# Spreading the first one-hot table's ids across partitions by a ones matmul instead of a broadcast DMA, with the warm-up matmuls split around it

A Trainium2 kernel in raw Bass, reviewed for correctness before it was run.

## The reference

~~~python
import numpy as np
import jax
import jax.numpy as jnp
def _softmax(x, axis=-1):
    return jax.nn.softmax(x, axis=axis)
def _gelu(x):
    return jax.nn.gelu(x, approximate=True)
def _silu(x):
    return jax.nn.silu(x)
def _sigmoid(x):
    return jax.nn.sigmoid(x)
def _layernorm(x, axis=-1, eps=1e-05):
    m = jnp.mean(x, axis=axis, keepdims=True)
    v = jnp.var(x, axis=axis, keepdims=True)
    return (x - m) / jnp.sqrt(v + eps)
def _scatter_add(tgt, idx, src, axis=0):
    return tgt.at[idx].add(src)
def _segment_sum(src, seg, n):
    return jax.ops.segment_sum(src, seg, n)
kernel_name = 'mk_dlrm_tower_d1_rec_r8_eea472'
def setup_inputs(seed: int=0):
    np.random.seed(seed)
    _w = jnp.asarray
    def _rec_inputs():
        import jax
        import jax.numpy as jnp
        _tk = jax.random.key(seed)
        ids = jnp.stack([jax.random.randint(jax.random.fold_in(_tk, 200 + f), (512,), 0, v, jnp.int32) for f, v in enumerate([125000, 1000, 1000, 1000, 1250, 1000, 12500, 1000, 12500, 1250, 1250, 1250, 12500, 12500, 12500, 12500, 1000, 1250, 1000, 1000, 1000, 12500, 1000, 12500, 1250, 1250])], axis=1)
        tbl_0 = 0.05 * jax.random.normal(jax.random.fold_in(_tk, 500 + 0), (125000, 128), jnp.float32)
        tbl_1 = 0.05 * jax.random.normal(jax.random.fold_in(_tk, 500 + 1), (1000, 128), jnp.float32)
        tbl_2 = 0.05 * jax.random.normal(jax.random.fold_in(_tk, 500 + 2), (1000, 128), jnp.float32)
        tbl_3 = 0.05 * jax.random.normal(jax.random.fold_in(_tk, 500 + 3), (1000, 128), jnp.float32)
        tbl_4 = 0.05 * jax.random.normal(jax.random.fold_in(_tk, 500 + 4), (1250, 128), jnp.float32)
        tbl_5 = 0.05 * jax.random.normal(jax.random.fold_in(_tk, 500 + 5), (1000, 128), jnp.float32)
        tbl_6 = 0.05 * jax.random.normal(jax.random.fold_in(_tk, 500 + 6), (12500, 128), jnp.float32)
        tbl_7 = 0.05 * jax.random.normal(jax.random.fold_in(_tk, 500 + 7), (1000, 128), jnp.float32)
        tbl_8 = 0.05 * jax.random.normal(jax.random.fold_in(_tk, 500 + 8), (12500, 128), jnp.float32)
        tbl_9 = 0.05 * jax.random.normal(jax.random.fold_in(_tk, 500 + 9), (1250, 128), jnp.float32)
        tbl_10 = 0.05 * jax.random.normal(jax.random.fold_in(_tk, 500 + 10), (1250, 128), jnp.float32)
        tbl_11 = 0.05 * jax.random.normal(jax.random.fold_in(_tk, 500 + 11), (1250, 128), jnp.float32)
        tbl_12 = 0.05 * jax.random.normal(jax.random.fold_in(_tk, 500 + 12), (12500, 128), jnp.float32)
        tbl_13 = 0.05 * jax.random.normal(jax.random.fold_in(_tk, 500 + 13), (12500, 128), jnp.float32)
        tbl_14 = 0.05 * jax.random.normal(jax.random.fold_in(_tk, 500 + 14), (12500, 128), jnp.float32)
        tbl_15 = 0.05 * jax.random.normal(jax.random.fold_in(_tk, 500 + 15), (12500, 128), jnp.float32)
        tbl_16 = 0.05 * jax.random.normal(jax.random.fold_in(_tk, 500 + 16), (1000, 128), jnp.float32)
        tbl_17 = 0.05 * jax.random.normal(jax.random.fold_in(_tk, 500 + 17), (1250, 128), jnp.float32)
        tbl_18 = 0.05 * jax.random.normal(jax.random.fold_in(_tk, 500 + 18), (1000, 128), jnp.float32)
        tbl_19 = 0.05 * jax.random.normal(jax.random.fold_in(_tk, 500 + 19), (1000, 128), jnp.float32)
        tbl_20 = 0.05 * jax.random.normal(jax.random.fold_in(_tk, 500 + 20), (1000, 128), jnp.float32)
        tbl_21 = 0.05 * jax.random.normal(jax.random.fold_in(_tk, 500 + 21), (12500, 128), jnp.float32)
        tbl_22 = 0.05 * jax.random.normal(jax.random.fold_in(_tk, 500 + 22), (1000, 128), jnp.float32)
        tbl_23 = 0.05 * jax.random.normal(jax.random.fold_in(_tk, 500 + 23), (12500, 128), jnp.float32)
        tbl_24 = 0.05 * jax.random.normal(jax.random.fold_in(_tk, 500 + 24), (1250, 128), jnp.float32)
        tbl_25 = 0.05 * jax.random.normal(jax.random.fold_in(_tk, 500 + 25), (1250, 128), jnp.float32)
        _rk = jax.random.fold_in(_tk, 7)
        r_bottom_output = -0.000520686 + 1.00062 * jax.random.normal(jax.random.fold_in(_rk, 101), (512, 128), jnp.float32)
        W_top1 = 0.0456912 * jax.random.normal(jax.random.fold_in(_tk, 801), (479, 512), jnp.float32)
        W_top2 = 0.0441942 * jax.random.normal(jax.random.fold_in(_tk, 802), (512, 256), jnp.float32)
        W_top3 = 0.0625 * jax.random.normal(jax.random.fold_in(_tk, 803), (256, 1), jnp.float32)
        b_top1 = jnp.zeros((512,), jnp.float32)
        b_top2 = jnp.zeros((256,), jnp.float32)
        return (r_bottom_output, ids, tbl_0, tbl_1, tbl_2, tbl_3, tbl_4, tbl_5, tbl_6, tbl_7, tbl_8, tbl_9, tbl_10, tbl_11, tbl_12, tbl_13, tbl_14, tbl_15, tbl_16, tbl_17, tbl_18, tbl_19, tbl_20, tbl_21, tbl_22, tbl_23, tbl_24, tbl_25, W_top1, b_top1, W_top2, b_top2, W_top3)
    r_bottom_output, ids, tbl_0, tbl_1, tbl_2, tbl_3, tbl_4, tbl_5, tbl_6, tbl_7, tbl_8, tbl_9, tbl_10, tbl_11, tbl_12, tbl_13, tbl_14, tbl_15, tbl_16, tbl_17, tbl_18, tbl_19, tbl_20, tbl_21, tbl_22, tbl_23, tbl_24, tbl_25, W_top1, b_top1, W_top2, b_top2, W_top3 = _rec_inputs()
    def _L0_rec_setup():
        import jax, jax.numpy as jnp
        import numpy as np
        NUM_FEATURES = 27
        _TRIU_I, _TRIU_J = np.triu_indices(NUM_FEATURES, k=1)
        key = jax.random.key(seed)
        k1, k2 = jax.random.split(key)
        bottom_output = jax.random.normal(k1, (2048, 128), dtype=jnp.float32)
        embeddings = jax.random.normal(k2, (2048, 26, 128), dtype=jnp.float32)
        return {'bottom_output': bottom_output, 'embeddings': embeddings}
    _L0_rec_all = _L0_rec_setup()
    _L0_rec_in = {k: v for k, v in _L0_rec_all.items() if k in ()}
    del _L0_rec_all
    return {'r_bottom_output': r_bottom_output, 'ids': ids, 'tbl_0': tbl_0, 'tbl_1': tbl_1, 'tbl_2': tbl_2, 'tbl_3': tbl_3, 'tbl_4': tbl_4, 'tbl_5': tbl_5, 'tbl_6': tbl_6, 'tbl_7': tbl_7, 'tbl_8': tbl_8, 'tbl_9': tbl_9, 'tbl_10': tbl_10, 'tbl_11': tbl_11, 'tbl_12': tbl_12, 'tbl_13': tbl_13, 'tbl_14': tbl_14, 'tbl_15': tbl_15, 'tbl_16': tbl_16, 'tbl_17': tbl_17, 'tbl_18': tbl_18, 'tbl_19': tbl_19, 'tbl_20': tbl_20, 'tbl_21': tbl_21, 'tbl_22': tbl_22, 'tbl_23': tbl_23, 'tbl_24': tbl_24, 'tbl_25': tbl_25, 'W_top1': W_top1, 'b_top1': b_top1, 'W_top2': W_top2, 'b_top2': b_top2, 'W_top3': W_top3}
def reference(r_bottom_output, ids, tbl_0, tbl_1, tbl_2, tbl_3, tbl_4, tbl_5, tbl_6, tbl_7, tbl_8, tbl_9, tbl_10, tbl_11, tbl_12, tbl_13, tbl_14, tbl_15, tbl_16, tbl_17, tbl_18, tbl_19, tbl_20, tbl_21, tbl_22, tbl_23, tbl_24, tbl_25, W_top1, b_top1, W_top2, b_top2, W_top3):
    import jax
    import jax.numpy as jnp
    def _L0_rec_ref(bottom_output, embeddings):
        import jax, jax.numpy as jnp
        import numpy as np
        NUM_FEATURES = 27
        _TRIU_I, _TRIU_J = np.triu_indices(NUM_FEATURES, k=1)
        all_emb = jnp.concatenate([bottom_output[:, None, :], embeddings], axis=1)
        gram = jnp.einsum('bfd,bgd->bfg', all_emb, all_emb)
        return gram[:, _TRIU_I, _TRIU_J]
    e = jnp.stack([tbl_0[ids[:, 0]], tbl_1[ids[:, 1]], tbl_2[ids[:, 2]], tbl_3[ids[:, 3]], tbl_4[ids[:, 4]], tbl_5[ids[:, 5]], tbl_6[ids[:, 6]], tbl_7[ids[:, 7]], tbl_8[ids[:, 8]], tbl_9[ids[:, 9]], tbl_10[ids[:, 10]], tbl_11[ids[:, 11]], tbl_12[ids[:, 12]], tbl_13[ids[:, 13]], tbl_14[ids[:, 14]], tbl_15[ids[:, 15]], tbl_16[ids[:, 16]], tbl_17[ids[:, 17]], tbl_18[ids[:, 18]], tbl_19[ids[:, 19]], tbl_20[ids[:, 20]], tbl_21[ids[:, 21]], tbl_22[ids[:, 22]], tbl_23[ids[:, 23]], tbl_24[ids[:, 24]], tbl_25[ids[:, 25]]], axis=1)
    z = _L0_rec_ref(r_bottom_output, e)
    z = z.reshape(z.shape[0], -1)
    h = jnp.concatenate([z, r_bottom_output], axis=1)
    h = jnp.maximum(h @ W_top1 + b_top1, 0.0)
    h = jnp.maximum(h @ W_top2 + b_top2, 0.0)
    y = h @ W_top3
    return y
_drawn_inputs = setup_inputs
def setup_inputs(seed=0):
    import zlib
    import numpy as np
    out = dict(_drawn_inputs(seed))
    spreads = {'b_top1': (0.0, 0.1), 'b_top2': (0.0, 0.1)}
    factors = {}
    for name, (base, spread) in spreads.items():
        noise = np.random.default_rng([zlib.crc32(name.encode()), seed]).standard_normal(out[name].shape)
        drawn = base * np.exp(spread * noise) if base else spread * noise
        out[name] = jnp.asarray(drawn.astype(out[name].dtype))
    for name, factor in factors.items():
        out[name] = (out[name] * factor).astype(out[name].dtype)
    return out
~~~

## The kernel before

This version passed the check below.

~~~python
import concourse.bass as bass
from concourse import mybir
from contextlib import ExitStack
P = 128
B = 512
T = B // P
D = 128
NF = 27
FP = 32
NJ = 4
Q = P // NJ
HALF = NF // 2 + 1
NBLK = 3
H1, H2 = 512, 256
C1, C2 = H1 // P, H2 // P
ONEHOT = [1, 2, 3, 5, 7, 16, 18, 19, 20, 22, 24]
GATHER = [f for f in range(26) if f not in ONEHOT]
NO = len(ONEHOT)
NG = len(GATHER)
CUT = NBLK * 4
TURN_SLOTS = [*range(1, CUT), *range(HALF, HALF + NG + 1 - CUT)]
HOT_SLOTS = [CUT, CUT + 1, NF - 2, NF - 1, *range(HALF + NG + 1 - CUT, NF - 2)]
SLOTS = [0] + [None] * (NF - 1)
for _n, _s in enumerate(TURN_SLOTS):
    SLOTS[_s] = GATHER[_n] + 1
for _n, _s in enumerate(HOT_SLOTS):
    SLOTS[_s] = ONEHOT[_n] + 1
ROWS = [*range(NF), CUT, CUT + 1, NF - 1, NF - 1, CUT + 1]
PAIR_ROWS = {0: [(CUT, 2, (0, 1)), (NF, 2, (0, 1)), (NF + 4, 1, (1,))], 1: [(NF - 2, 2, (0, 1)), (NF + 2, 2, (1, 1))]}
COPIES = {1: (0, 0), 2: (0, 1), 3: (1, 0), 4: (0, 2), 6: (1, 1)}
OP = 125
ORS = [8] * 10 + [10]
OR = max(ORS)
HALF_OF = [r // 2 for r in ORS]
BEFORE = [sum(ORS[:i]) for i in range(NO + 1)]
NPAIRS = (NO + 1) // 2
TB = 4
_cuts = [0, TB, 2 * TB, CUT - 1, NG - 1, NG]
BATCHES = list(zip(_cuts[:-1], _cuts[1:]))
NBT = len(BATCHES)
PACE = {4 + 3 * n: ("hot", n) for n in range(1, NO + 1)}
PACE.update({39: ("gram", 1), 41: ("gram", 2), 43: ("gram", 3), 45: ("gram", 4), 47: ("l1", 1), 49: ("l1", 2),
             51: ("l2", 1), 53: ("gram", 5), 55: ("l1", 3), 57: ("gram", 6), 58: ("l1", 4)})
NBANK = 2
NTBL = 3
NHOT = 3
HR = 8
NPAIR = 3
WARM = 17
GH = 16
NH = Q // GH
GB = GH // 2
GW = HALF
def steps():
    hot = [("hot", i) for i in range(NO)]
    turn = [[("turn", t, n) for n in range(NBT)] for t in range(T)]
    gram = [[("gram", t, h) for h in range(NH)] for t in range(T)]
    l1 = [[("l1", t, g) for g in range(2)] for t in range(T)]
    l2 = [[("l2", t, m) for m in range(C2)] for t in range(T)]
    merge, l3 = ([(layer, t) for t in range(T)] for layer in ("merge", "l3"))
    early = turn[0] + turn[1]
    out = hot[:3]
    for n, x in enumerate(hot[3:]):
        out += early[n:n + 1] + [x]
    out += early[NO - 3:]
    out += [gram[0][0], turn[2][0], gram[0][1], merge[0], gram[1][0], turn[2][1], turn[2][2], gram[1][1]]
    out += [l1[0][0], turn[2][3], turn[2][4], l1[0][1], merge[1], ("bottom", 1), gram[2][0], *l2[0]]
    out += [l1[1][0], l3[0], turn[3][0], gram[2][1], l1[1][1], merge[2], turn[3][1], ("bottom", 2), *l2[1], turn[3][2]]
    out += [l1[2][0], l3[1], turn[3][3], ("column", 2, 2), turn[3][4], l1[2][1]]
    return out + [*gram[3], merge[3], ("bottom", 3), ("rest", T - 1), *l2[2], ("last", T - 1), l3[2], *l2[3], l3[3]]
STEPS = steps()
L1_ENDS = [("l1", t, 1) for t in range(T - 1)] + [("last", T - 1)]
TURNS = [x for x in STEPS if x[0] == "turn"]
TAKERS = ["dve" if x[1:] == (T - 1, 3) else "act" for x in TURNS]
def column(s, row):
    if row < NF:
        c = s if s < row < s + HALF else s + HALF
        return c if c != row else None
    if row < NF + 3:
        return s if ROWS[row] == NF - 1 else s + HALF
    if s == 0:
        return CUT
    return CUT + 1 if s == 1 and ROWS[row] == NF - 1 else None
def pair_place():
    places = []
    for a in range(4):
        for b in range(NBLK):
            for row in range(FP):
                c = column(4 * b + a, row)
                if c is not None:
                    i, j = sorted((SLOTS[ROWS[row]], SLOTS[c]))
                    places.append((FP * a + row, b, i * NF - i * (i + 1) // 2 + j - i - 1))
    return places
def tower(nc, bottom, ids, ids_t, tbls, hot_tbls, w1p, w1b, w2, small, out):
    fp32, fp32r, bf16, i32 = (mybir.dt.float32, mybir.dt.float32r, mybir.dt.bfloat16, mybir.dt.int32)
    ALU = mybir.AluOpType
    ACT = mybir.ActivationFunctionType
    ctx = ExitStack()
    with ctx:
        def sb(name, shape, dt=fp32):
            return ctx.enter_context(nc.sbuf_tensor(name, shape, dt))
        def ps(name, shape):
            return ctx.enter_context(nc.psum_tensor(name, shape, fp32))
        def sem(name):
            return ctx.enter_context(nc.semaphore(name))
        ident = sb("ident", [P, P])
        ids_sb = sb("ids_sb", [P, T, 26], i32)
        emb = sb("emb", [P, 2, NG, D])
        bot_sb = sb("bot_sb", [P, T, P])
        embT = sb("embT", [P, T, Q, NJ, FP])
        z_sb = sb("z_sb", [P, 2, 2, NBLK + 1, NJ, Q])
        place_i = sb("place_i", [P, NBLK + 1, NJ, Q], i32)
        far = sb("far", [P, NBLK, NJ, Q])
        row_no = sb("row_no", [P, NJ, Q])
        main_row = sb("main_row", [P, 1])
        other = sb("other", [P, NBLK, NJ, Q], i32)
        corner = sb("corner", [P, NJ, Q], i32)
        w1p_sb = sb("w1p_sb", [P, NBLK, H1])
        w1b_sb = sb("w1b_sb", [P, H1])
        w2_sb = sb("w2_sb", [P, C1, H2])
        small_sb = sb("small_sb", [P, C1 + 2 * C2])
        b1_sb = small_sb[:, 0:C1]
        b2_sb = small_sb[:, C1:C1 + C2]
        w3_sb = small_sb[:, C1 + C2:]
        h1_sb = sb("h1_sb", [P, C1, P])
        h2_sb = sb("h2_sb", [P, C2, P])
        y_sb = sb("y_sb", [P, T])
        warm_sb = sb("warm_sb", [P, B], bf16)
        row_i = sb("row_i", [P, 2, OR], i32)
        row_f = sb("row_f", [P, 2, OR])
        tbl_sb = sb("tbl_sb", [P, (NTBL - 1) * HR + OR, D])
        upper_sb = sb("upper_sb", [P, HR + OR, D], fp32r)
        lower_sb = sb("lower_sb", [P, HR + OR, D], fp32r)
        ids_bc = sb("ids_bc", [P, NTBL, 2, B], i32)
        hot = sb("hot", [P, (NHOT - 1) * HR + OR, B], fp32r)
        turn_ps = [ps(f"turn_ps{i}", [P, TB * P]) for i in range(NBANK)]
        gram_ps = [ps(f"gram_ps{h}", [P, 2, B]) for h in range(NH)]
        mlp_ps = ps("mlp_ps", [P, 2, B])
        pair_ps = [*gram_ps, mlp_ps]
        h1_pair = [mlp_ps[:, c // 2, c % 2 * P:(c % 2 + 1) * P] for c in range(C1)]
        h1_last = [mlp_ps[:, 0, 0:P], turn_ps[0][:, 0:P], turn_ps[1][:, 0:P], gram_ps[0][:, 0, 0:P]]
        h2_pair = [mlp_ps[:, 1, m * P:(m + 1) * P] for m in range(C2)]
        h2_last = [mlp_ps[:, m, 0:P] for m in range(C2)]
        y_ps = mlp_ps[:, 1, 3 * P:3 * P + 1]
        y_last = turn_ps[0][:, P:P + 1]
        ids_in = sem("ids_in")
        bottom_in = sem("bottom_in")
        bottom_out = sem("bottom_out")
        w1_in, w2_in, small_in = sem("w1_in"), sem("w2_in"), sem("small_in")
        tbl_in = [sem(f"tbl_in{i}") for i in range(NTBL)]
        first_in = sem("first_in")
        idbc_in = [sem(f"idbc_in{i}") for i in range(NTBL)]
        gathered = [[sem(f"gathered{t}_{n}") for n in range(NBT)] for t in range(T)]
        const_set = sem("const_set")
        ident_zero = sem("ident_zero")
        place_set = sem("place_set")
        row_ready = sem("row_ready")
        less_ready = sem("less_ready")
        upper_ready = sem("upper_ready")
        lower_ready = sem("lower_ready")
        hot_ready = sem("hot_ready")
        warm_ready = sem("warm_ready")
        place_ready = sem("place_ready")
        other_ready = sem("other_ready")
        merged = sem("merged")
        z_rest_ready = sem("z_rest_ready")
        z0_ready = sem("z0_ready")
        turn_done = sem("turn_done")
        hot_done = sem("hot_done")
        hot_out = [sem(f"hot_out{n}") for n in range(NPAIR)]
        turn_out = {"act": sem("turn_out_act"), "dve": sem("turn_out_dve")}
        gram_done = sem("gram_done")
        gram_out = {"act": sem("gram_out_act"), "dve": sem("gram_out_dve")}
        l1_done, l2_done, l3_done = sem("l1_done"), sem("l2_done"), sem("l3_done")
        h1_ready = {"act": sem("h1_act"), "dve": sem("h1_dve")}
        h2_ready = {"act": sem("h2_act"), "dve": sem("h2_dve")}
        y_out = sem("y_out")
        stored = sem("stored")
        block = ctx.enter_context(nc.Block())
        def wait_copied(eng, bank, whole=True):
            n = len(range(bank, NPAIRS, NPAIR))
            eng.wait_ge(hot_out[bank], n + (whole and (NPAIRS - 1) % NPAIR == bank))
        def block_of(i, places, r):
            return (i - NO) % places * HR + r
        def blocks(i, places, r, n):
            first = block_of(i, places, r)
            return slice(first, first + n)
        def wait_turned(eng, u):
            e = TAKERS[u]
            eng.wait_ge(turn_out[e], sum(TAKERS[v] == e for v in range(u + 1)))
        def wait_features(eng, t):
            last = TURNS.index(("turn", t, NBT - 1))
            for e in ("act", "dve"):
                n = sum(TAKERS[v] == e for v in range(last + 1))
                if n:
                    eng.wait_ge(turn_out[e], n)
            if t == 0:
                for bank in range(NPAIR):
                    wait_copied(eng, bank, whole=False)
                eng.wait_ge(bottom_out, 1)
        def take_turn(eng, copy, x):
            u = TURNS.index(x)
            s0, s1 = BATCHES[x[2]]
            eng.wait_ge(turn_done, u + 1)
            src = turn_ps[u % NBANK][:, 0:(s1 - s0) * P].rearrange("p (s j q) -> p j q s", s=s1 - s0, j=NJ)
            first = TURN_SLOTS[s0]
            dst = embT[:, x[1], :, :, first:first + s1 - s0].rearrange("p q j s -> p j q s")
            copy(dst, src).then_inc(turn_out[TAKERS[u]], 1)
        def take_gram(eng, copy, t, h, quadrants, who):
            eng.wait_ge(gram_done, t * NH + h + 1)
            if h == 0 and t >= 2:
                eng.wait_ge(l1_done, 2 * (t - 1))
            for j in quadrants:
                for a in range(4):
                    nb = NBLK + (a < 2)
                    own = gram_ps[h][FP * j:FP * (j + 1), :, j % 2 * 2 * GW + a:]
                    own = bass.AP(own.tensor, own.offset, [own.ap[0], [GW, 2], [4, nb], [B, 2], [4 * GW, GB]])
                    dst = z_sb[FP * a:FP * (a + 1), t % 2, :, 0:nb, j, h * GH:(h + 1) * GH]
                    last = copy(dst.rearrange("p w b (k q) -> p w b k q", k=2), own)
            last.then_inc(gram_out[who], 1)
        def merge(dve, t):
            for e in ("act", "dve"):
                dve.wait_ge(gram_out[e], NH * (t + 1))
            part = z_sb[:, t % 2]
            nc.vector.copy_predicated(part[:, 0, 1:NBLK], other[:, 1:NBLK], part[:, 1, 1:NBLK])\
                .then_inc(z_rest_ready, 1)
            nc.vector.copy_predicated(part[:, 0, 0], other[:, 0], part[:, 1, 0]).then_inc(merged, 1)
            dve.wait_ge(merged, t + 1)
            nc.vector.copy_predicated(part[0:2 * FP, 0, 0], corner[0:2 * FP], part[0:2 * FP, 0, NBLK])\
                .then_inc(z0_ready, 1)
        def place_masks(dve):
            dve.wait_ge(place_set, 1)
            for a in range(4):
                quad = slice(FP * a, FP * (a + 1))
                nc.vector.tensor_scalar(far[quad], place_i[quad, 0:NBLK], float(-FP * a - a - HALF // 2), None,
                                        ALU.add).then_inc(place_ready, 1)
                nc.vector.tensor_scalar(row_no[quad], place_i[quad, 0], float(-FP * a), None, ALU.add)\
                    .then_inc(place_ready, 1)
            dve.wait_ge(place_ready, 8)
            nc.vector.tensor_tensor(far[:], far[:], far[:], ALU.mult).then_inc(place_ready, 1)
            nc.vector.tensor_scalar(main_row[:], row_no[:, 0, 0:1], NF + 1.5, None, ALU.is_lt).then_inc(place_ready, 1)
            nc.vector.tensor_scalar(corner[:], row_no[:], NF + 2.5, None, ALU.is_gt)
            dve.wait_ge(place_ready, 10)
            nc.vector.tensor_scalar(other[:], far[:], float((HALF // 2 - 1) ** 2) + 0.5, main_row[:, 0:1],
                                    ALU.is_gt, ALU.mult).then_inc(other_ready, 1)
            dve.wait_ge(other_ready, 1)
        def relu(eng, who, out, src, bias):
            if who == "act":
                return nc.scalar.activation(out, src, ACT.Relu, bias=bias)
            return nc.vector.tensor_scalar(out, src, bias, 0.0, ALU.add, ALU.max)
        def h1_place(t):
            return h1_pair if t < T - 1 else h1_last
        def y_place(t):
            return y_ps if t < T - 1 else y_last
        def h1_taker(t, c):
            return ("act", "dve")[c // 2 if t < T - 1 else c % 2]
        def layer1_out(eng, who, t):
            if t == 0:
                eng.wait_ge(small_in, 16)
            for c in range(C1):
                if h1_taker(t, c) == who:
                    eng.wait_ge(l1_done, 2 * t + (c // 2 if t < T - 1 else c) + 1)
                    relu(eng, who, h1_sb[:, c, :], h1_place(t)[c], b1_sb[:, c:c + 1]).then_inc(h1_ready[who], 1)
        def layer2_out(eng, who, t):
            place = h2_pair if t < T - 1 else h2_last
            for m in range(C2):
                if who == ("act" if t < T - 1 or m == 0 else "dve"):
                    eng.wait_ge(l2_done, t + 1 if t < T - 1 else t + m + 1)
                    relu(eng, who, h2_sb[:, m, :], place[m], b2_sb[:, m:m + 1]).then_inc(h2_ready[who], 1)
        @block.sync
        def _(sp):
            def load_rows(i, r0, r1, table, landed):
                sp.dma_start(tbl_sb[:, blocks(i, NTBL, r0, r1 - r0), :], table[:, r0:r1, :]).then_inc(landed, 16)
            def load_table(i):
                a = i % NTBL
                if i >= NTBL:
                    sp.wait_ge(lower_ready, 2 * (i - NTBL + 1))
                sp.dma_start(ids_bc[:, a, 0, :], ids_t[i:i + 1, :].to_broadcast([P, B])).then_inc(idbc_in[a], 16)
                table = hot_tbls[:, BEFORE[i]:BEFORE[i + 1], :]
                if i == 0:
                    load_rows(i, 0, HALF_OF[0], table, first_in)
                    load_rows(i, HALF_OF[0], ORS[0], table, tbl_in[a])
                else:
                    load_rows(i, 0, ORS[i], table, tbl_in[a])
            sp.dma_start(ids_sb[:], ids.rearrange("(p t) f -> p t f", p=P)).then_inc(ids_in, 16)
            load_table(0)
            load_table(1)
            for i in range(2, 5):
                load_table(i)
            sp.dma_start(bot_sb[:], bottom.rearrange("d (t n) -> d t n", t=T)).then_inc(bottom_in, 16)
            for i in range(5, NO):
                load_table(i)
            sp.dma_start(w1p_sb[:], w1p).then_inc(w1_in, 16)
            sp.dma_start(w1b_sb[:], w1b).then_inc(w1_in, 16)
            sp.dma_start(w2_sb[:], w2.rearrange("(k p) n -> p k n", p=P)).then_inc(w2_in, 16)
            sp.dma_start(small_sb[:], small).then_inc(small_in, 16)
            sp.wait_ge(y_out, T)
            sp.dma_start(out.rearrange("(p t) o -> p (t o)", t=T), y_sb[:]).then_inc(stored, 16)
            sp.wait_ge(stored, 16)
        @block.gpsimd
        def _(pool):
            pool.memset(ident[:], 0.0).then_inc(ident_zero, 1)
            pool.iota(row_i[:, 0], pattern=[[1, OR]], base=0, channel_multiplier=ORS[0]).then_inc(const_set, 1)
            pool.iota(row_i[:, 1], pattern=[[1, OR]], base=0, channel_multiplier=OR).then_inc(const_set, 1)
            pool.iota(place_i[:], pattern=[[-4, NBLK + 1], [0, NJ], [0, Q]], base=0,
                      channel_multiplier=1).then_inc(place_set, 1)
            pool.wait_ge(ident_zero, 1)
            pool.affine_select(out=ident[:], in_=ident[:], compare_op=ALU.not_equal, fill=1.0, base=0,
                               pattern=[[-1, P]], channel_multiplier=1).then_inc(const_set, 1)
            pool.wait_ge(ids_in, 16)
            for t in range(T):
                for n, (s0, s1) in enumerate(BATCHES):
                    if t >= 2:
                        pool.wait_ge(turn_done, TURNS.index(("turn", t - 2, n)) + 1)
                    for s in range(s0, s1):
                        f = GATHER[s]
                        if t * NG + s in PACE:
                            stage, n_done = PACE[t * NG + s]
                            pool.wait_ge({"hot": hot_done, "gram": gram_done, "l1": l1_done, "l2": l2_done}[stage],
                                         n_done)
                        pool.indirect_dma_start(emb[:, t % 2, s, :], None, tbls[f],
                                                bass.IndirectOffsetOnAxis(ids_sb[:, t, f:f + 1], 0))\
                            .then_inc(gathered[t][n], 16)
        @block.scalar
        def _(act):
            def less_one(i):
                a = i % NTBL
                act.wait_ge(idbc_in[a], 16 * (i // NTBL + 1))
                if i >= NTBL:
                    act.wait_ge(hot_ready, BEFORE[i - NTBL + 1])
                nc.scalar.activation(ids_bc[0:OP, a, 1, :], ids_bc[0:OP, a, 0, :], ACT.Copy, bias=-1.0)\
                    .then_inc(less_ready, 1)
            def upper_part(i, halves=(0, 1)):
                b, a = i % 2, i % NTBL
                if i >= 2:
                    act.wait_ge(hot_done, i - 1)
                    act.wait_ge(lower_ready, 2 * (i - 1))
                n = HALF_OF[i]
                for r in [n * h for h in halves]:
                    if i == 0 and r == 0:
                        act.wait_ge(first_in, 16)
                    else:
                        act.wait_ge(tbl_in[a], 16 * (i // NTBL + 1))
                    nc.scalar.copy(upper_sb[0:OP, blocks(i, 2, r, n)], tbl_sb[0:OP, blocks(i, NTBL, r, n)])\
                        .then_inc(upper_ready, 1)
            def pair_out(k, part):
                act.wait_ge(hot_done, min(2 * k + 2, NO))
                pair = pair_ps[k % NPAIR]
                own = [(HOT_SLOTS[2 * k], 2, (0, 1)) if 2 * k + 1 < NO else (HOT_SLOTS[2 * k], 1, (0,))]
                rows = PAIR_ROWS.get(k, own)
                row, n, of = rows[part]
                for tiles in ([slice(0, T)] if k < NPAIRS - 1 else [slice(0, 1), slice(1, T)]):
                    nt = tiles.stop - tiles.start
                    if n == 1 or of[0] == of[1]:
                        src = pair[:, of[0]:of[0] + 1].to_broadcast([P, n, B]) if n > 1 else pair[:, of[0]:of[0] + 1]
                    else:
                        src = pair[:]
                    last = nc.scalar.copy(
                        embT[:, tiles, :, :, row:row + n].rearrange("p t q j s -> p t j q s"),
                        src[:, :, tiles.start * P:tiles.stop * P].rearrange("p s (t j q) -> p t j q s", t=nt, j=NJ))
                    if part == len(rows) - 1:
                        last.then_inc(hot_out[k % NPAIR], 1)
            upper_part(0, halves=(0,))
            less_one(0)
            upper_part(0, halves=(1,))
            less_one(1)
            for x in STEPS:
                if x[0] == "hot" and x[1] + 1 < NO:
                    upper_part(x[1] + 1)
                if x[0] == "hot":
                    i = x[1]
                    if i + 2 < NO:
                        less_one(i + 2)
                    if i in COPIES:
                        pair_out(*COPIES[i])
                    elif i % 2 == 1 or i == NO - 1:
                        pair_out(i // 2, 0)
                    if i == 8:
                        act.wait_ge(bottom_in, 16)
                        nc.scalar.copy(embT[:, :, :, :, 0].rearrange("p t q j -> p t j q"),
                                       bot_sb[:].rearrange("p t (j q) -> p t j q", j=NJ)).then_inc(bottom_out, 1)
                elif x[0] == "turn" and TAKERS[TURNS.index(x)] == "act":
                    take_turn(act, nc.scalar.copy, x)
                elif x[0] == "gram":
                    take_gram(act, nc.scalar.copy, x[1], x[2], (2, 3), "act")
                elif x in L1_ENDS:
                    layer1_out(act, "act", x[1])
                elif x[0] == "l2" and x[2] == C2 - 1:
                    layer2_out(act, "act", x[1])
                elif x[0] == "l3":
                    t = x[1]
                    act.wait_ge(l3_done, t + 1)
                    nc.scalar.copy(y_sb[:, t:t + 1], y_place(t)).then_inc(y_out, 1)
        @block.vector
        def _(dve):
            nc.vector.memset(warm_sb[:], 0.0).then_inc(warm_ready, 1)
            dve.wait_ge(const_set, 2)
            nc.vector.tensor_copy(row_f[:], row_i[:]).then_inc(row_ready, 1)
            dve.wait_ge(row_ready, 1)
            for i in range(NO):
                b, a = i % 2, i % NTBL
                dve.wait_ge(idbc_in[a], 16 * (i // NTBL + 1))
                if i >= NHOT:
                    dve.wait_ge(hot_done, i - NHOT + 1)
                rows = row_f[:, int(ORS[i] == OR)]
                single = HALF_OF[0] if i == 0 else 0
                for r in range(single):
                    nc.vector.tensor_scalar(hot[0:OP, block_of(i, NHOT, r), :], ids_bc[0:OP, a, 0, :], rows[0:OP, r:r + 1],
                                            None, ALU.is_equal).then_inc(hot_ready, 1)
                dve.wait_ge(less_ready, i + 1)
                for r in range(single, ORS[i], 2):
                    nc.vector.tensor_scalar(hot[0:OP, blocks(i, NHOT, r, 2), :], ids_bc[0:OP, a, :, :],
                                            rows[0:OP, r:r + 1], None, ALU.is_equal).then_inc(hot_ready, 2)
                if i >= 2:
                    dve.wait_ge(hot_done, i - 1)
                dve.wait_ge(upper_ready, 2 * (i + 1))
                step = HALF_OF[i] if i < 2 else ORS[i]
                for r in range(0, ORS[i], step):
                    nc.vector.tensor_tensor(lower_sb[0:OP, blocks(i, 2, r, step)],
                                            tbl_sb[0:OP, blocks(i, NTBL, r, step)],
                                            upper_sb[0:OP, blocks(i, 2, r, step)].bitcast(fp32),
                                            ALU.subtract).then_inc(lower_ready, step // HALF_OF[i])
            place_masks(dve)
            for x in STEPS:
                if x[0] == "turn" and TAKERS[TURNS.index(x)] == "dve":
                    take_turn(dve, nc.vector.tensor_copy, x)
                elif x[0] == "gram":
                    t = x[1]
                    h = x[2]
                    take_gram(dve, nc.vector.tensor_copy, t, h, (0, 1), "dve")
                elif x[0] == "merge":
                    merge(dve, x[1])
                elif x in L1_ENDS:
                    layer1_out(dve, "dve", x[1])
                elif x[0] == "l2" and x[2] == C2 - 1:
                    layer2_out(dve, "dve", x[1])
        @block.tensor
        def _(pe):
            pe.wait_ge(warm_ready, 1)
            for _ in range(WARM):
                nc.tensor.matmul(turn_ps[0][:], warm_sb[:, 0:P], warm_sb[:], start=True, stop=True)
            def hot_table(i):
                b, bank = i % 2, pair_ps[i // 2 % NPAIR][:, i % 2]
                if i // 2 >= NPAIR:
                    pe.wait_ge(hot_out[i // 2 % NPAIR], i // 2 // NPAIR)
                n = HALF_OF[i]
                for r in range(ORS[i]):
                    if r % n == 0:
                        pe.wait_ge(upper_ready, 2 * i + r // n + 1)
                    pe.wait_ge(hot_ready, BEFORE[i] + r + 1)
                    nc.tensor.matmul(bank, upper_sb[0:OP, block_of(i, 2, r), :], hot[0:OP, block_of(i, NHOT, r), :],
                                     start=(r == 0), stop=False)
                for r in range(ORS[i]):
                    if r % n == 0:
                        pe.wait_ge(lower_ready, 2 * i + r // n + 1)
                    last = nc.tensor.matmul(bank, lower_sb[0:OP, block_of(i, 2, r), :], hot[0:OP, block_of(i, NHOT, r), :],
                                            start=False, stop=(r == ORS[i] - 1))
                last.then_inc(hot_done, 1)
            def transposes(t, n):
                s0, s1 = BATCHES[n]
                u = TURNS.index(("turn", t, n))
                if n == 0 and t == 0:
                    pe.wait_ge(const_set, 3)
                pe.wait_ge(gathered[t][n], 16 * (s1 - s0))
                if u >= NBANK:
                    wait_turned(pe, u - NBANK)
                for s in range(s0, s1):
                    last = nc.tensor.transpose(turn_ps[u % NBANK][:, (s - s0) * P:(s - s0 + 1) * P],
                                               emb[:, t % 2, s, :], ident[:])
                last.then_inc(turn_done, 1)
            def gram(t, h):
                if h == 0:
                    wait_features(pe, t)
                if t == 0 and h == 1:
                    wait_copied(pe, 1)
                if t == 1 and h == 0:
                    wait_copied(pe, (NPAIRS - 1) % NPAIR)
                if t > 0:
                    for who in ("act", "dve"):
                        pe.wait_ge(gram_out[who], (t - 1) * NH + h + 1)
                for q in range(GH):
                    for j in range(0, NJ, 2):
                        own = embT[:, t, h * GH + q, j:j + 2, :]
                        windows = bass.AP(own.tensor, own.offset, [own.ap[0], [FP, 2], [HALF, 2], [1, GW]])
                        out = gram_ps[h][FP * j:FP * (j + 2), q // GB, q % GB * 4 * GW:(q % GB + 1) * 4 * GW]
                        last = nc.tensor.matmul(out, own.rearrange("p j s -> p (j s)"), windows,
                                                start=True, stop=True)
                last.then_inc(gram_done, 1)
            def bottom(t, c):
                nc.tensor.matmul(h1_place(t)[c], w1b_sb[:, c * P:(c + 1) * P], bot_sb[:, t],
                                 start=True, stop=False)
            def first_bottom(t):
                if t == 0:
                    pe.wait_ge(w1_in, 32)
                    wait_copied(pe, 2)
                else:
                    pe.wait_ge(h1_ready["act"], 2 * t)
                bottom(t, 0)
            def layer1_column(t, c):
                if t > 0 and c == 2:
                    pe.wait_ge(y_out, t)
                if c > 0:
                    bottom(t, c)
                else:
                    pe.wait_ge(z_rest_ready, t + 1)
                    pe.wait_ge(z0_ready, t + 1)
                for b in (*range(1, NBLK), 0):
                    last = nc.tensor.matmul(h1_place(t)[c], w1p_sb[:, b, c * P:(c + 1) * P],
                                            z_sb[:, t % 2, 0, b, :, :].rearrange("p j q -> p (j q)"),
                                            start=False, stop=(b == 0))
                return last
            def layer1(t, g):
                if t == 0 and g == 0:
                    first_bottom(t)
                for c in (2 * g, 2 * g + 1):
                    if ("column", t, c) not in STEPS:
                        last = layer1_column(t, c)
                last.then_inc(l1_done, 1)
            def other_bottoms(t):
                for u in range(len(TURNS) - NBANK, len(TURNS)):
                    wait_turned(pe, u)
                for c in range(1, C1):
                    if c == C1 - 1:
                        for who in ("act", "dve"):
                            pe.wait_ge(gram_out[who], t * NH + 1)
                    bottom(t, c)
            def layer1_last(t):
                pe.wait_ge(z_rest_ready, T)
                for blocks in ((1, 2), (0,)):
                    if blocks == (0,):
                        pe.wait_ge(z0_ready, T)
                    for c in range(C1):
                        for b in blocks:
                            last = nc.tensor.matmul(h1_place(t)[c], w1p_sb[:, b, c * P:(c + 1) * P],
                                                    z_sb[:, t % 2, 0, b, :, :].rearrange("p j q -> p (j q)"),
                                                    start=False, stop=(b == 0))
                        if blocks == (0,):
                            last.then_inc(l1_done, 1)
            def layer2(t, m):
                if t == 0 and m == 0:
                    pe.wait_ge(w2_in, 16)
                place = h2_pair if t < T - 1 else h2_last
                if t < T - 1 and m == 0:
                    pe.wait_ge(h1_ready["dve"], 2 * t + 2)
                if t == T - 1 and m == 1:
                    pe.wait_ge(y_out, t)
                for c in range(C1):
                    if m == 0:
                        n = c % 2 if t < T - 1 else c // 2
                        pe.wait_ge(h1_ready[h1_taker(t, c)], 2 * t + n + 1)
                    last = nc.tensor.matmul(place[m], w2_sb[:, c, m * P:(m + 1) * P], h1_sb[:, c, :],
                                            start=(c == 0), stop=(c == C1 - 1))
                if t == T - 1 or m == C2 - 1:
                    last.then_inc(l2_done, 1)
            def layer3(t):
                if t < T - 1:
                    pe.wait_ge(h2_ready["act"], C2 * (t + 1))
                for m in range(C2):
                    if t == T - 1:
                        pe.wait_ge(h2_ready[("act", "dve")[m]], (C2 * t + 1, 1)[m])
                    last = nc.tensor.matmul(y_place(t), h2_sb[:, m, :], w3_sb[:, m:m + 1],
                                            start=(m == 0), stop=(m == C2 - 1))
                last.then_inc(l3_done, 1)
            for x in STEPS:
                if x[0] == "hot":
                    hot_table(x[1])
                elif x[0] == "turn":
                    transposes(x[1], x[2])
                elif x[0] == "gram":
                    gram(x[1], x[2])
                elif x[0] == "column":
                    layer1_column(x[1], x[2])
                elif x[0] == "l1":
                    layer1(x[1], x[2])
                elif x[0] == "bottom":
                    first_bottom(x[1])
                elif x[0] == "rest":
                    other_bottoms(x[1])
                elif x[0] == "last":
                    layer1_last(x[1])
                elif x[0] == "l2":
                    layer2(x[1], x[2])
                elif x[0] == "l3":
                    layer3(x[1])
def kernel(**inputs):
    import numpy as _np
    import concourse.bacc as _bacc
    from concourse import mybir as _mybir
    from concourse.bass_utils import run_bass_kernel_spmd as _run
    nc = _bacc.Bacc("TRN2", target_bir_lowering=False, num_devices=1)
    pairs = NF * (NF - 1) // 2
    w1 = _np.asarray(inputs["W_top1"])
    ids = _np.asarray(inputs["ids"])
    w1_pairs = _np.zeros((P, NBLK, H1), w1.dtype)
    for part, block, row in pair_place():
        w1_pairs[part, block] = w1[row]
    hot_tables = _np.zeros((P, BEFORE[NO], D), _np.asarray(inputs["tbl_1"]).dtype)
    for i, f in enumerate(ONEHOT):
        hot_tables[:OP, BEFORE[i]:BEFORE[i + 1]] = _np.asarray(inputs[f"tbl_{f}"]).reshape(OP, ORS[i], D)
    laid = {
        "bottom_t": _np.asarray(inputs["r_bottom_output"]).reshape(P, T, D).transpose(2, 1, 0).reshape(D, B),
        "ids": ids,
        "ids_t": ids[:, ONEHOT].T.reshape(NO, P, T).transpose(0, 2, 1).reshape(NO, B),
        **{f"tbl_{f}": inputs[f"tbl_{f}"] for f in GATHER},
        "hot_tables": hot_tables,
        "w1_pairs": w1_pairs,
        "w1_bottom": w1[pairs:],
        "W_top2": inputs["W_top2"],
        "small": _np.concatenate([_np.asarray(inputs[n]).reshape(-1, P).T for n in ("b_top1", "b_top2", "W_top3")], 1),
    }
    arrays, aps = {}, {}
    for name, a in laid.items():
        a = _np.ascontiguousarray(a)
        arrays[f"in_{name}_dram"] = a
        aps[name] = nc.dram_tensor(f"in_{name}_dram", a.shape, _mybir.dt.from_np(a.dtype),
                                   kind="ExternalInput").ap()
    out = nc.dram_tensor("out_0_dram", (B, 1), _mybir.dt.float32, kind="ExternalOutput").ap()
    tower(nc, aps["bottom_t"], aps["ids"], aps["ids_t"], {f: aps[f"tbl_{f}"] for f in GATHER}, aps["hot_tables"],
          aps["w1_pairs"], aps["w1_bottom"], aps["W_top2"], aps["small"], out)
    r = _run(nc, [arrays], core_ids=[0])
    return r.results[0]["out_0_dram"]
~~~

## The change

The first one-hot table waited on a DMA that repeats one row of 512 ids on 128 partitions. This version loads that row once into partition 0, casts it to fp32r on the Vector engine, and lets two K=1 matmuls with a stationary operand of ones copy it to all partitions, one PSUM bank for the Vector engine and one for the Scalar engine. The Scalar engine then puts the integer ids and the ids less one into `ids_bc` for the remaining compares. The row and its cast borrow space in `z_sb` and `hot` that is idle at the start, and the warm-up matmuls go before and after the spread.

~~~diff
--- before.py
+++ after.py
@@ -45,9 +45,9 @@
 NTBL = 3
 NHOT = 3
 HR = 8
 NPAIR = 3
-WARM = 17
+WARM = (5, 5)
 GH = 16
 NH = Q // GH
 GB = GH // 2
 GW = HALF
@@ -132,24 +132,30 @@
         upper_sb = sb("upper_sb", [P, HR + OR, D], fp32r)
         lower_sb = sb("lower_sb", [P, HR + OR, D], fp32r)
         ids_bc = sb("ids_bc", [P, NTBL, 2, B], i32)
         hot = sb("hot", [P, (NHOT - 1) * HR + OR, B], fp32r)
+        ids_row = z_sb[0:1].rearrange("p s w b j q -> p (s w b j q)")[:, 0:B].bitcast(i32)
+        ids_row_r = hot[0:1, NHOT * HR, :]
+        one_r = sb("one_r", [1, 1], fp32r)
         turn_ps = [ps(f"turn_ps{i}", [P, TB * P]) for i in range(NBANK)]
         gram_ps = [ps(f"gram_ps{h}", [P, 2, B]) for h in range(NH)]
         mlp_ps = ps("mlp_ps", [P, 2, B])
         pair_ps = [*gram_ps, mlp_ps]
         h1_pair = [mlp_ps[:, c // 2, c % 2 * P:(c % 2 + 1) * P] for c in range(C1)]
         h1_last = [mlp_ps[:, 0, 0:P], turn_ps[0][:, 0:P], turn_ps[1][:, 0:P], gram_ps[0][:, 0, 0:P]]
         h2_pair = [mlp_ps[:, 1, m * P:(m + 1) * P] for m in range(C2)]
         h2_last = [mlp_ps[:, m, 0:P] for m in range(C2)]
+        first_ids = {"dve": mlp_ps[:, 0], "act": mlp_ps[:, 1]}
         y_ps = mlp_ps[:, 1, 3 * P:3 * P + 1]
         y_last = turn_ps[0][:, P:P + 1]
         ids_in = sem("ids_in")
         bottom_in = sem("bottom_in")
         bottom_out = sem("bottom_out")
         w1_in, w2_in, small_in = sem("w1_in"), sem("w2_in"), sem("small_in")
         tbl_in = [sem(f"tbl_in{i}") for i in range(NTBL)]
         first_in = sem("first_in")
+        row_in, row_cast = sem("row_in"), sem("row_cast")
+        spread, first_id = sem("spread"), sem("first_id")
         idbc_in = [sem(f"idbc_in{i}") for i in range(NTBL)]
         gathered = [[sem(f"gathered{t}_{n}") for n in range(NBT)] for t in range(T)]
         const_set = sem("const_set")
         ident_zero = sem("ident_zero")
@@ -274,9 +280,12 @@
             def load_table(i):
                 a = i % NTBL
                 if i >= NTBL:
                     sp.wait_ge(lower_ready, 2 * (i - NTBL + 1))
-                sp.dma_start(ids_bc[:, a, 0, :], ids_t[i:i + 1, :].to_broadcast([P, B])).then_inc(idbc_in[a], 16)
+                if i == 0:
+                    sp.dma_start(ids_row, ids_t[0:1, :]).then_inc(row_in, 16)
+                else:
+                    sp.dma_start(ids_bc[:, a, 0, :], ids_t[i:i + 1, :].to_broadcast([P, B])).then_inc(idbc_in[a], 16)
                 table = hot_tbls[:, BEFORE[i]:BEFORE[i + 1], :]
                 if i == 0:
                     load_rows(i, 0, HALF_OF[0], table, first_in)
                     load_rows(i, HALF_OF[0], ORS[0], table, tbl_in[a])
@@ -324,12 +333,14 @@
         @block.scalar
         def _(act):
             def less_one(i):
                 a = i % NTBL
-                act.wait_ge(idbc_in[a], 16 * (i // NTBL + 1))
+                if i > 0:
+                    act.wait_ge(idbc_in[a], 16 * (i // NTBL + (a > 0)))
                 if i >= NTBL:
                     act.wait_ge(hot_ready, BEFORE[i - NTBL + 1])
-                nc.scalar.activation(ids_bc[0:OP, a, 1, :], ids_bc[0:OP, a, 0, :], ACT.Copy, bias=-1.0)\
+                src = ids_bc[0:OP, a, 0, :] if i > 0 else first_ids["act"][0:OP]
+                nc.scalar.activation(ids_bc[0:OP, a, 1, :], src, ACT.Copy, bias=-1.0)\
                     .then_inc(less_ready, 1)
             def upper_part(i, halves=(0, 1)):
                 b, a = i % 2, i % NTBL
                 if i >= 2:
@@ -359,8 +370,10 @@
                         embT[:, tiles, :, :, row:row + n].rearrange("p t q j s -> p t j q s"),
                         src[:, :, tiles.start * P:tiles.stop * P].rearrange("p s (t j q) -> p t j q s", t=nt, j=NJ))
                     if part == len(rows) - 1:
                         last.then_inc(hot_out[k % NPAIR], 1)
+            act.wait_ge(spread, 2)
+            nc.scalar.copy(ids_bc[0:OP, 0, 0, :], first_ids["act"][0:OP]).then_inc(first_id, 1)
             upper_part(0, halves=(0,))
             less_one(0)
             upper_part(0, halves=(1,))
             less_one(1)
@@ -395,18 +408,28 @@
         def _(dve):
             nc.vector.memset(warm_sb[:], 0.0).then_inc(warm_ready, 1)
             dve.wait_ge(const_set, 2)
             nc.vector.tensor_copy(row_f[:], row_i[:]).then_inc(row_ready, 1)
+            dve.wait_ge(warm_ready, 1)
+            nc.vector.tensor_scalar(one_r[:], warm_sb[0:1, 0:1], 1.0, None, ALU.add).then_inc(row_cast, 1)
+            dve.wait_ge(row_in, 16)
+            nc.vector.tensor_copy(ids_row_r, ids_row).then_inc(row_cast, 1)
             dve.wait_ge(row_ready, 1)
             for i in range(NO):
                 b, a = i % 2, i % NTBL
-                dve.wait_ge(idbc_in[a], 16 * (i // NTBL + 1))
+                if i == 0:
+                    dve.wait_ge(spread, 1)
+                else:
+                    dve.wait_ge(idbc_in[a], 16 * (i // NTBL + (a > 0)))
                 if i >= NHOT:
                     dve.wait_ge(hot_done, i - NHOT + 1)
                 rows = row_f[:, int(ORS[i] == OR)]
                 single = HALF_OF[0] if i == 0 else 0
                 for r in range(single):
-                    nc.vector.tensor_scalar(hot[0:OP, block_of(i, NHOT, r), :], ids_bc[0:OP, a, 0, :], rows[0:OP, r:r + 1],
+                    if r == 2:
+                        dve.wait_ge(first_id, 1)
+                    own = first_ids["dve"][0:OP] if r < 2 else ids_bc[0:OP, a, 0, :]
+                    nc.vector.tensor_scalar(hot[0:OP, block_of(i, NHOT, r), :], own, rows[0:OP, r:r + 1],
                                             None, ALU.is_equal).then_inc(hot_ready, 1)
                 dve.wait_ge(less_ready, i + 1)
                 for r in range(single, ORS[i], 2):
                     nc.vector.tensor_scalar(hot[0:OP, blocks(i, NHOT, r, 2), :], ids_bc[0:OP, a, :, :],
@@ -436,10 +459,17 @@
                     layer2_out(dve, "dve", x[1])
         @block.tensor
         def _(pe):
             pe.wait_ge(warm_ready, 1)
-            for _ in range(WARM):
-                nc.tensor.matmul(turn_ps[0][:], warm_sb[:, 0:P], warm_sb[:], start=True, stop=True)
+            def warm(n):
+                for _ in range(n):
+                    nc.tensor.matmul(turn_ps[0][:], warm_sb[:, 0:P], warm_sb[:], start=True, stop=True)
+            warm(WARM[0])
+            pe.wait_ge(row_cast, 2)
+            for who in ("dve", "act"):
+                nc.tensor.matmul(first_ids[who], one_r[:].to_broadcast([1, P]), ids_row_r, start=True, stop=True)\
+                    .then_inc(spread, 1)
+            warm(WARM[1])
             def hot_table(i):
                 b, bank = i % 2, pair_ps[i // 2 % NPAIR][:, i % 2]
                 if i // 2 >= NPAIR:
                     pe.wait_ge(hot_out[i // 2 % NPAIR], i // 2 // NPAIR)
@@ -447,15 +477,15 @@
                 for r in range(ORS[i]):
                     if r % n == 0:
                         pe.wait_ge(upper_ready, 2 * i + r // n + 1)
                     pe.wait_ge(hot_ready, BEFORE[i] + r + 1)
-                    nc.tensor.matmul(bank, upper_sb[0:OP, block_of(i, 2, r), :], hot[0:OP, block_of(i, NHOT, r), :],
-                                     start=(r == 0), stop=False)
+                    nc.tensor.matmul(bank, upper_sb[0:OP, block_of(i, 2, r), :],
+                                     hot[0:OP, block_of(i, NHOT, r), :], start=(r == 0), stop=False)
                 for r in range(ORS[i]):
                     if r % n == 0:
                         pe.wait_ge(lower_ready, 2 * i + r // n + 1)
-                    last = nc.tensor.matmul(bank, lower_sb[0:OP, block_of(i, 2, r), :], hot[0:OP, block_of(i, NHOT, r), :],
-                                            start=False, stop=(r == ORS[i] - 1))
+                    last = nc.tensor.matmul(bank, lower_sb[0:OP, block_of(i, 2, r), :],
+                                            hot[0:OP, block_of(i, NHOT, r), :], start=False, stop=(r == ORS[i] - 1))
                 last.then_inc(hot_done, 1)
             def transposes(t, n):
                 s0, s1 = BATCHES[n]
                 u = TURNS.index(("turn", t, n))
~~~

## The check

The check is the build for the chip, then a run in the instruction-level simulator with its race detector on. The run must end, and the outputs must be finite and agree with the reference within bounds. The ways it can end:

A. it passes
B. a data race: two accesses to the same memory (SBUF, PSUM or DRAM) that nothing orders, a PSUM bank conflict among them
C. a semaphore race: a wait that different increments can meet, or an increment or clear that is not ordered with a wait and can change what the wait sees
D. deadlock or hang: instructions wait on each other for ever, whether the build finds the cycle, the simulator stops, or the run times out
E. NaN or inf turns up in an output or on the way
F. wrong values: finite, but they differ from the reference by more than the check allows
G. a read of memory that was never written or still holds another tile's data, or an access out of bounds
H. the build refuses the kernel: no space, an operand or instruction that the hardware rules do not allow, or a check of the builder such as low-precision accumulation
I. the chip stops the program with an error

## The review, before the run

**Borrowed `z_sb` row.** `ids_row` is partition 0, elements 0 to 511 of 2048, which is `z_sb[0, 0, 0]`. SP writes it (`row_in`, 16) and DVE reads it after `dve.wait_ge(row_in, 16)`. The next writers are both halves of `take_gram(0, …)`. They wait on `gram_done`, which PE raises only after `pe.wait_ge(row_cast, 2)`, so DVE's read is finished. The gram copies overwrite all of it before `merge` reads.

**Borrowed `hot` row.** `ids_row_r` is row 24 of 26. `block_of(i, NHOT, r)` starts at 8, 16, 0 for i = 0, 1, 2, and eight-row tables end by row 23. Only table 10, at 16 with ten rows, reaches row 24. Its write waits for `hot_done` 8, after both spread matmuls in PE order.

**PSUM.** `first_ids` takes both banks of `mlp_ps`, one 2 KiB bank per [128, 512] output. DVE reads bank 0 after `spread` 1; ACT reads bank 1 after `spread` 2. PE's write to bank 1 can overlap DVE's reads of bank 0, but the banks differ, so the PSUM page's collision rule is not met. The next PE write to bank 0 is `hot_table(4)`, after `hot_ready` 33, past DVE's r = 0, 1. Bank 1 is rewritten by `hot_table(5)`, after `upper_ready` 11; ACT issues its copy and `less_one(0)` before the second `upper_ready` increment. Warm matmuls touch only `turn_ps[0]`, whose later users are ordered through PE.

**Counts.**
- `idbc_in[0]` loses the increment of table 0. Tables 3, 6 and 9 now give 16, 32, 48, and `16 * (i // NTBL + (a > 0))` waits for exactly those. For a = 1, 2 the formula is unchanged.
- `row_cast`: two DVE increments, PE waits for 2.
- `spread`: two PE increments in order, waits of 1 and 2.
- `first_id`: one increment, one wait at r == 2, which lies inside `range(single)` since `HALF_OF[0]` is 4.

**`ids_bc` slot 0.** ACT writes row 0, then row 1. DVE reads row 0 from r = 2 after `first_id`, and both rows from r = 4 after `less_ready` 1. The table 3 DMA into row 0 waits for `lower_ready` 2, after all of these. Partitions 125 to 127 stay unwritten for table 0, but every read is `0:OP`.

**Deadlock.** The new chain is SP → DVE → PE → ACT and DVE. DVE's cast needs `const_set` 2 from Pool and the row DMA; neither depends on ACT or PE. PE's wait comes after only five warm matmuls. There is no cycle.

**Numerics.** Table 1 has 1000 rows, so ids are at most 999 and need ten significant bits. fp32r is rounded (hence the upper/lower split), but a two-term split that restores fp32 accuracy implies about twelve bits per term. 1.0 × id summed over K = 1 is exact, so `is_equal` and the conversions to int32 hold. An id of 0 gives -1, as before. `one_r` is bf16 zero plus 1.0, read after `warm_ready`.

**Space.** The tensors come to about 212,160 bytes per partition with 32-byte padding; `one_r` adds 32. The SBUF page gives about 208 KiB usable, about 212,800 bytes, so about 600 remain. Four more semaphores still fit.

**Least trust.** `one_r[:].to_broadcast([1, P])` as the stationary operand: a step of 0 over 128 columns, fp32r, one active row. Earlier fp32r matmuls had unit step and K = 125. The TensorE page's fast-weight-load column step range includes 0, and both fp32r operands are written by DVE as fp32r. The moving and output patterns are contiguous with 512 elements. Nothing seen forbids it, though a builder check could.

Chances: A 82%, B 4%, C 1%, D 1%, E 1%, F 3%, G 1%, H 6%, I 1%.
Forecast: A.

## The result

The version passed the check. It also gave the right result on a Trainium2 chip.

## An earlier try

An earlier version of this change failed with a data race:

~~~text
PsumBankConflict: PSUM bank conflict (core 0): Activation READ(mlp_ps) and the earlier DVE READ(mlp_ps) both use PSUM bank 6, partitions 0-31, and nothing orders them: the earlier instruction is DVE instruction #6 and engine Activation is only synchronized with DVE instructions through #4. Two engines may not access one 2048-byte PSUM bank within the same 32-partition quadrant at the same time, reads included and whether or not their bytes overlap (here partitions 0-124 on DVE and 0-124 on Activation): the bank is one single-ported RAM per partition and the hardware does not arbitrate. On trn2 the NEFF runs to completion and NRT reports TRAINIUM_NC_ERROR_TYPE_PSUM_COLLISION (NRT_EXEC_COMPLETED_WITH_ERR, code 1004), a colliding read can return corrupted data and a colliding Activation or DVE write is mostly dropped; measured for every pairing of a PE write, an Activation read or write and a DVE read or write in one block, clean across quadrants and across banks. Order the two with a semaphore wait, or put them on different banks. (neuron-cc's scheduler fences such pairs, in a pass concourse does not run; Tile serializes the accesses to each PSUM bank.)
[cut]
~~~

From that version to this one:

~~~diff
--- before.py
+++ after.py
@@ -144,7 +144,7 @@
         h1_last = [mlp_ps[:, 0, 0:P], turn_ps[0][:, 0:P], turn_ps[1][:, 0:P], gram_ps[0][:, 0, 0:P]]
         h2_pair = [mlp_ps[:, 1, m * P:(m + 1) * P] for m in range(C2)]
         h2_last = [mlp_ps[:, m, 0:P] for m in range(C2)]
-        first_ids = mlp_ps[:, 0]
+        first_ids = {"dve": mlp_ps[:, 0], "act": mlp_ps[:, 1]}
         y_ps = mlp_ps[:, 1, 3 * P:3 * P + 1]
         y_last = turn_ps[0][:, P:P + 1]
         ids_in = sem("ids_in")
@@ -338,7 +338,7 @@
                     act.wait_ge(idbc_in[a], 16 * (i // NTBL + (a > 0)))
                 if i >= NTBL:
                     act.wait_ge(hot_ready, BEFORE[i - NTBL + 1])
-                src = ids_bc[0:OP, a, 0, :] if i > 0 else first_ids[0:OP]
+                src = ids_bc[0:OP, a, 0, :] if i > 0 else first_ids["act"][0:OP]
                 nc.scalar.activation(ids_bc[0:OP, a, 1, :], src, ACT.Copy, bias=-1.0)\
                     .then_inc(less_ready, 1)
             def upper_part(i, halves=(0, 1)):
@@ -371,8 +371,8 @@
                         src[:, :, tiles.start * P:tiles.stop * P].rearrange("p s (t j q) -> p t j q s", t=nt, j=NJ))
                     if part == len(rows) - 1:
                         last.then_inc(hot_out[k % NPAIR], 1)
-            act.wait_ge(spread, 1)
-            nc.scalar.copy(ids_bc[0:OP, 0, 0, :], first_ids[0:OP]).then_inc(first_id, 1)
+            act.wait_ge(spread, 2)
+            nc.scalar.copy(ids_bc[0:OP, 0, 0, :], first_ids["act"][0:OP]).then_inc(first_id, 1)
             upper_part(0, halves=(0,))
             less_one(0)
             upper_part(0, halves=(1,))
@@ -427,7 +427,7 @@
                 for r in range(single):
                     if r == 2:
                         dve.wait_ge(first_id, 1)
-                    own = first_ids[0:OP] if r < 2 else ids_bc[0:OP, a, 0, :]
+                    own = first_ids["dve"][0:OP] if r < 2 else ids_bc[0:OP, a, 0, :]
                     nc.vector.tensor_scalar(hot[0:OP, block_of(i, NHOT, r), :], own, rows[0:OP, r:r + 1],
                                             None, ALU.is_equal).then_inc(hot_ready, 1)
                 dve.wait_ge(less_ready, i + 1)
@@ -465,8 +465,9 @@
                     nc.tensor.matmul(turn_ps[0][:], warm_sb[:, 0:P], warm_sb[:], start=True, stop=True)
             warm(WARM[0])
             pe.wait_ge(row_cast, 2)
-            nc.tensor.matmul(first_ids, one_r[:].to_broadcast([1, P]), ids_row_r, start=True, stop=True)\
-                .then_inc(spread, 1)
+            for who in ("dve", "act"):
+                nc.tensor.matmul(first_ids[who], one_r[:].to_broadcast([1, P]), ids_row_r, start=True, stop=True)\
+                    .then_inc(spread, 1)
             warm(WARM[1])
             def hot_table(i):
                 b, bank = i % 2, pair_ps[i // 2 % NPAIR][:, i % 2]
@@ -477,13 +478,13 @@
                     if r % n == 0:
                         pe.wait_ge(upper_ready, 2 * i + r // n + 1)
                     pe.wait_ge(hot_ready, BEFORE[i] + r + 1)
-                    nc.tensor.matmul(bank, upper_sb[0:OP, block_of(i, 2, r), :], hot[0:OP, block_of(i, NHOT, r), :],
-                                     start=(r == 0), stop=False)
+                    nc.tensor.matmul(bank, upper_sb[0:OP, block_of(i, 2, r), :],
+                                     hot[0:OP, block_of(i, NHOT, r), :], start=(r == 0), stop=False)
                 for r in range(ORS[i]):
                     if r % n == 0:
                         pe.wait_ge(lower_ready, 2 * i + r // n + 1)
-                    last = nc.tensor.matmul(bank, lower_sb[0:OP, block_of(i, 2, r), :], hot[0:OP, block_of(i, NHOT, r), :],
-                                            start=False, stop=(r == ORS[i] - 1))
+                    last = nc.tensor.matmul(bank, lower_sb[0:OP, block_of(i, 2, r), :],
+                                            hot[0:OP, block_of(i, NHOT, r), :], start=False, stop=(r == ORS[i] - 1))
                 last.then_inc(hot_done, 1)
             def transposes(t, n):
                 s0, s1 = BATCHES[n]
~~~

## Which parts matter

Each of these was run through the same check:

- the change without its part at lines 278 to 331 (from `sp.dma_start(ids_bc[:, a, 0, :], ids_t[i:i + 1, :].to_broadcast([P, B]`) of the kernel before: deadlocked ("DeadlockException: Deadlock detected! / simulate(): machine quiescent with 28 timeline(s) still parked — deadlock: /   core 0 I-126: parked on SemWait { wait: SyncWait { sync_type: semaphore, id: 152, ant_name: Some("hot_done"), wait_mode: sem_ge_imm, wait_value: Some(1), wait_reg: None }, receive_overhead_ns: 8 }")
- the change without its part at lines 363 to 399 (from `upper_part(0, halves=(0,))`) of the kernel before: read memory that it had not written, or went out of bounds ("RuntimeError: Attempt to read data for psum tensor mlp_ps (id: 5) accessed memory that's uninitialized")

## Why

**The two PSUM copies of the ids.** The earlier try decides this place. It had one copy, `first_ids = mlp_ps[:, 0]`, which ACT's copy and DVE's first compares both read after `spread` 1. Both were ordered behind PE, but nothing ordered them against each other. The tool reported it: "Activation READ(mlp_ps) and the earlier DVE READ(mlp_ps) both use PSUM bank 6". Two reads of the same bytes are a conflict there.

This version writes the ids twice, `first_ids = {"dve": mlp_ps[:, 0], "act": mlp_ps[:, 1]}`. Each half of `mlp_ps` is 512 fp32, one 2 KiB bank. DVE waits `dve.wait_ge(spread, 1)` and ACT waits `act.wait_ge(spread, 2)`. PE runs the two matmuls in the order dve, act, so each value stands for the right bank.

**ACT's second read.** `less_one(0)` also reads `first_ids["act"]`, and for i = 0 it has no wait of its own. Only the earlier `act.wait_ge(spread, 2)` in ACT's stream covers it. With the part at lines 363 to 399 left out, that wait and DVE's cast are gone. PE stays at `pe.wait_ge(row_cast, 2)`, the bank is never written, and the run ended with "Attempt to read data for psum tensor mlp_ps (id: 5) accessed memory that's uninitialized". DVE would still be held at `spread`, so by code order the reader is ACT.

**The chain that starts table 0.** SP loads the row, DVE casts it after `dve.wait_ge(row_in, 16)`, PE spreads it after five warm matmuls. Without the part at lines 278 to 331, SP has no `sp.dma_start(ids_row, ids_t[0:1, :]).then_inc(row_in, 16)`. DVE then stops before its table loop, PE stops before `hot_table(0)`, and ACT stops at `spread` before its first `upper_part`.

The quoted waiter wants `hot_done` at 1, and the increment it needs lies in `hot_table(0)`, after PE's stuck wait. ACT and DVE never get as far as a `hot_done` wait, so it must be Pool, at gather index 7, the first key of `PACE`. The message as quoted shows one of 28 parked timelines, so the root, `row_in`, is read from the code.

**Counts.** Table 0 no longer increments `idbc_in[0]`. Tables 3, 6 and 9 bring it to 16, 32 and 48, which `16 * (i // NTBL + (a > 0))` asks for. Had the old formula stayed, DVE at table 3 would want 32. The next increment comes from `load_table(6)`, where SP first waits for `lower_ready` 8, that is, for table 3 to be finished. That would deadlock (not run).

**Borrowed memory.** `ids_row` is `z_sb[0, 0, 0]`, whose next writers wait on `gram_done`. PE raises that after `row_cast` 2, when DVE's read is over. `ids_row_r` is row 24 of `hot`. Eight-row tables end at row 23, and table 10, at rows 16 to 25, waits for `hot_done` 8. Table 0 uses rows 8 to 15. With `NHOT * HR` replaced by 8 or 9, one of table 0's first two compares, which follow `spread` 1 alone, could overwrite the source while PE still reads it for the second spread (not run).

**Next writers of the banks.** `hot_table(4)` and `hot_table(5)` write the two banks. They need `hot_ready` 33 and 41. DVE raises more than 4 only after `less_ready` 1, when both engines have finished with the PSUM copies.

**Numbers.** Ids are at most 999, and the product is 1.0 × id with K = 1. The result agreed in the simulator and on the chip.

**Not settled.** No run tests the borrowed rows, the changed counts or the DVE loop alone. Nothing shown gives fp32r's width or a time for either version.

## On a chip

A simulator pass alone would leave open whether an fp32r matmul with a step-0 stationary operand carries the ids exactly on silicon; nothing shown states fp32r's precision, but the one reported Trainium2 run gave the right result. Keeping the two readers on separate banks matters there as well, since the Trainium skill's page "PSUM — Partial Sum Buffer" says the hardware does not arbitrate such collisions and a colliding read mostly returns wrong data.

## The review in hindsight

The forecast was right. The deciding step was the PSUM paragraph: "DVE reads bank 0 after `spread` 1; ACT reads bank 1 after `spread` 2." It separates the two readers by bank, not just from the writer, which is exactly what the earlier try lacked. The recount of `idbc_in` and the bound on row 24 of `hot` were worked out with numbers and agree with the code.

One point was thin. The review treats ACT's copy and `less_one(0)` together and does not say that `less_one(0)` has no wait for i = 0, so that it rests on program order behind `act.wait_ge(spread, 2)`. In the run without the part at lines 363 to 399, with DVE's cast gone too, nothing held that read back.

The least trust went to the broadcast stationary operand. The build accepted it and the values were right. The twelve-bit figure for fp32r was inferred, and no run measures it.

## What to carry to other kernels

When one PSUM result feeds two engines that read the same 32-partition quadrant of it, order the readers against each other or give each its own bank; waiting on the writer is not enough, as the earlier try showed with two reads. When a wait becomes conditional, find the earlier line in that engine's stream that now covers the read: the run without the part that holds it, and without DVE's cast, ended in an uninitialised read. When a new load feeds a chain of engines, check that its semaphore really is incremented, since the run without the load was reported at a `hot_done` wait far from the cause.
